# A change to a kernel

A Trainium2 kernel in raw Bass. Each change is traced through the code before it is run; then its result is given, and at the end why.

## The inputs

From the reference program:

~~~python
kernel_name = 'mk_prb_d1_jaxref_r4_421ae0'
_drawn_inputs = setup_inputs
def setup_inputs(seed: int=0):
    np.random.seed(seed)
    _w = jnp.asarray
    def _L0_attn_setup():
        import jax, jax.numpy as jnp
        import numpy as np
        D_MODEL = 256
        N_HEADS = 16
        HEAD_DIM = D_MODEL // N_HEADS
        BUCKET = 64
        key = jax.random.key(seed)
        k1, k2, k3 = jax.random.split(key, 3)
        B, T = (4, 1024)
        x = jax.random.normal(k1, (B, T, D_MODEL), dtype=jnp.float32)
        W_qkv = jax.random.normal(k2, (3 * D_MODEL, D_MODEL), dtype=jnp.float32) * D_MODEL ** (-0.5)
        W_out = jax.random.normal(k3, (D_MODEL, D_MODEL), dtype=jnp.float32) * D_MODEL ** (-0.5)
        return {'x': x, 'W_qkv': W_qkv, 'W_out': W_out}
    _L0_attn_in = _L0_attn_setup()
    def _L0_ffn_setup():
        import jax, jax.numpy as jnp
        import numpy as np
        BLOCK = 16
        _GRID = jnp.array([0.0, 0.5, 1.0, 1.5, 2.0, 3.0, 4.0, 6.0], dtype=jnp.float32)
        _MID = jnp.array([0.25, 0.75, 1.25, 1.75, 2.5, 3.5, 5.0], dtype=jnp.float32)
        def fp4_quant_dequant(x):
            shape = x.shape
            xb = x.reshape(shape[:-1] + (shape[-1] // BLOCK, BLOCK))
            scale = jnp.max(jnp.abs(xb), axis=-1, keepdims=True) / 6.0
            scale = jnp.maximum(scale, jnp.float32(1e-12))
            xn = xb / scale
            idx = jnp.searchsorted(_MID, jnp.abs(xn))
            q = _GRID[idx] * jnp.sign(xn) * scale
            return q.reshape(shape)
        def fp4_linear(x, w):
            xq = fp4_quant_dequant(x)
            wq = fp4_quant_dequant(w)
            return jnp.einsum('bsk,nk->bsn', xq, wq)
        key = jax.random.key(seed)
        k1, k2, k3, k4 = jax.random.split(key, 4)
        H, I = (256, 704)
        x = jax.random.normal(k1, (4, 1024, H), dtype=jnp.float32)
        w_gate = jax.random.normal(k2, (I, H), dtype=jnp.float32) * 0.02
        w_up = jax.random.normal(k3, (I, H), dtype=jnp.float32) * 0.02
        w_down = jax.random.normal(k4, (H, I), dtype=jnp.float32) * 0.02
        return {'x': x, 'w_gate': w_gate, 'w_up': w_up, 'w_down': w_down}
    _L0_ffn_in = _L0_ffn_setup()
    _d = {'L0_attn_x': _L0_attn_in['x'], 'L0_attn_W_qkv': _L0_attn_in['W_qkv'], 'L0_attn_W_out': _L0_attn_in['W_out'], 'L0_ffn_w_gate': _L0_ffn_in['w_gate'], 'L0_ffn_w_up': _L0_ffn_in['w_up'], 'L0_ffn_w_down': _L0_ffn_in['w_down']}
    _x0 = _d['L0_attn_x']
    _d['L0_attn_x'] = jax.random.normal(jax.random.fold_in(jax.random.key(seed), 1), (8, 2048, 256), dtype=_x0.dtype)
    del _x0
    return _d
def setup_inputs(seed=0):
    import zlib
    import numpy as np
    out = dict(_drawn_inputs(seed))
    spreads = {}
    factors = {}
    for name, (base, spread) in spreads.items():
        noise = np.random.default_rng([zlib.crc32(name.encode()), seed]).standard_normal(out[name].shape)
        drawn = base * np.exp(spread * noise) if base else spread * noise
        out[name] = jnp.asarray(drawn.astype(out[name].dtype))
    for name, factor in factors.items():
        out[name] = (out[name] * factor).astype(out[name].dtype)
    return out
~~~

## The kernel

This version passes the check below. Parts that the changes do not touch are left out, as marked.

~~~python
import concourse.bass as bass
from concourse import mybir
from contextlib import ExitStack
def linear_attention_fp4_ffn_block(nc, x, wqkv_t, wout_t, wgate, wup, wdown, out):
    fp32, fp16, bf16, i32, u16 = mybir.dt.float32, mybir.dt.float16, mybir.dt.bfloat16, mybir.dt.int32, mybir.dt.uint16
    ALU = mybir.AluOpType
    ACT = mybir.ActivationFunctionType
    AX = mybir.AxisListType
    ABSMAX = bass.bass_isa.ReduceOp.absmax
    P = 128
    NTOK, D = x.shape
    NT = NTOK // P
    NP = NT // 2
    HEADS, HD = 16, 16
    BUCKET = 64
    SEQ = 2048
    SEQ_TILES = SEQ // BUCKET
    KC = D // P
    HG = 2
    HH = HEADS // (2 * HG)
    VW = HH * HD
    CW = VW + HH
    SW = CW + HH
    F = wgate.shape[0]
    FH = F // 2
    BL = 16
    XB, FB = D // BL, F // BL
    HT = 2 * F // P
    FC = F // P
    FR = F - FC * P
    WR = 8
    WP = F // WR
    XS = 2.0 ** 11
    EPS = 1e-5
    SIX = 1.0 / 6.0
    TINY = 1e-12
    MSQ = float((0.185 * 2.0 ** 22) ** 0.5)
    MROUND = 563.0 * 8192.0 + 4096.0
    SIX_TIE = SIX * (1.0 + 2.5 * 2.0 ** -23)
    TIE = 1.0 - 2.0 ** -22
# ... lines 41 to 47 stand in the diff
        def sb(name, shape, dt=fp32):
            return ctx.enter_context(nc.sbuf_tensor(name, shape, dt))
        def pb(name):
            return ctx.enter_context(nc.psum_tensor(name, [P, 512], fp32))
        def sem(name):
            return ctx.enter_context(nc.semaphore(name))
        raw_qkv = sb("raw_qkv", [P, KC, 3 * D])
        raw_out = sb("raw_out", [P, KC, D])
        raw_gate = sb("raw_gate", [WP, WR, D])
        raw_up = sb("raw_up", [WP, WR, D])
        raw_down = sb("raw_down", [P, KC, F])
        w_qkv = sb("w_qkv", [P, 2, KC, 3 * D], fp16)
        w_out = sb("w_out", [P, 2, KC, D], fp16)
        w_gate = sb("w_gate", [P, 2, KC, F], fp16)
        w_up = sb("w_up", [P, 2, KC, F], fp16)
        w_down_cat = sb("w_down_cat", [P, HT, D], fp16)
# ... lines 64 to 69 left out
        q_cols = sb("q_cols", [P, KC, 3 * F], fp16)
# ... lines 71 to 82 left out
        ident16 = sb("ident16", [P, P], fp16)
# ... lines 84 to 89 left out
        xring = sb("xring", [P, XCH, 2, D])
# ... lines 91 to 118 left out
        xq_s = sb("xq_s", [P, 2, 2, D], fp16)
        xqt = sb("xqt", [P, 2, 2, D], fp16)
# ... lines 121 to 132 left out
        hq_s = q_flat[:, 0:4 * F].rearrange("p (t k) -> p t k", t=2)
        hqt = q_flat[:, 4 * F:4 * F + 2 * HT * P].rearrange("p (t m k) -> p t m k", t=2, k=P)
# ... lines 135 to 142 left out
        tr16 = trp[:, 0:2 * P].bitcast(fp16)
# ... lines 144 to 168 left out
        q_max = sem("q_max")
        q_shift = sem("q_shift")
        q_exp = sem("q_exp")
        kv_done = sem("kv_done")
        qt_tr = sem("qt_tr")
        qt_done = sem("qt_done")
        ctx_done = sem("ctx_done")
        snap_done = sem("snap_done")
        num_done = sem("num_done")
        att_step = sem("att_step")
        att_tr = sem("att_tr")
        att_split = sem("att_split")
# ... lines 181 to 195 stand in the diff
        x_dram = x.rearrange("(q s n t p) d -> q n s p t d", s=2, t=2, p=BUCKET, n=SEQ_TILES // 2)
        out_dram = out.rearrange("(q s n t p) d -> q n s p t d", s=2, t=2, p=BUCKET, n=SEQ_TILES // 2)
        def after(t, per=1, nth=None):
            nth = per if nth is None else nth
# ... lines 200 to 205 stand in the diff
            return not isinstance(t, int) or 0 <= t < NT
        def pairs_of(ap):
            return ap.rearrange("p (o b i) -> p o b i", o=1, i=1).broadcast_to([P, BL // 2, ap.shape[1], 2])
        def twice(ap):
            return ap.rearrange("p (b i) -> p b i", i=1).broadcast_to([P, ap.shape[1], 2])
        def over_pairs(ap):
            return ap.rearrange("p (o c) -> p o c", o=1).broadcast_to([P, BL // 2, ap.shape[1]])
        block = ctx.enter_context(nc.Block())
        @block.sync
        def _(sp):
            step_rows = WP // (BL // 2)
            for done, dst, src in ((w_in[0], raw_gate, wgate), (w_in[1], raw_up, wup)):
                rows = src.rearrange("(o i p b) k -> o p b i k", i=2, p=step_rows, b=WR // 2)
                for o in range(BL // 2):
                    sp.dma_start(dst[o * step_rows:(o + 1) * step_rows, :, :].rearrange("p (b i) k -> p b i k", i=2),
                                 rows[o]).then_inc(done, 16)
            for done, dst, src in ((w_in[2], raw_down, wdown.rearrange("(c p) k -> p c k", p=P)),
                                   (w_in[3], raw_qkv, wqkv_t.rearrange("(c p) n -> p c n", p=P)),
                                   (w_in[4], raw_out, wout_t.rearrange("(c p) n -> p c n", p=P))):
                sp.dma_start(dst[:, :, :], src).then_inc(done, 16)
            SP_N = SEQ_TILES // 2
            halves = [slice(s * BUCKET, (s + 1) * BUCKET) for s in range(2)]
            def load(q, n):
# ... lines 229 to 261 stand in the diff
            nc.gpsimd.memset(ident32[:, :], 0.0).then_inc(pool_zero, 1)
            nc.gpsimd.memset(mask[:, :, :], 1.0).then_inc(pool_zero, 1)
            nc.gpsimd.memset(neg_half[:, :], -0.5).then_inc(pool_zero, 1)
            nc.gpsimd.memset(zeros16[:, :], 0.0).then_inc(pool_zero, 1)
            nc.gpsimd.memset(vaug[:, :, :, :, :, :], 0.0).then_inc(pool_zero, 1)
            nc.gpsimd.memset(var_mul[:, :], 1.0 / D * XS ** -2).then_inc(pool_zero, 1)
            nc.gpsimd.memset(var_add[:, :], EPS * XS ** -2).then_inc(pool_zero, 1)
            pool.wait_ge(pool_zero, 7)
            nc.gpsimd.affine_select(out=ident32[:, :], in_=ident32[:, :], compare_op=ALU.not_equal, fill=1.0,
                                    base=0, pattern=[[-1, P]], channel_multiplier=1).then_inc(pool_zero, 1)
            for i, (cols, pat) in enumerate(((mask[:, :, 0:VW].rearrange("p f (h e) -> p f h e", e=HD), [[-VW, 2], [-HD, HH], [0, HD]]),
                                             (mask[:, :, VW:CW], [[-VW, 2], [-HD, HH]]))):
                nc.gpsimd.affine_select(out=cols, in_=cols, compare_op=ALU.is_ge, fill=0.0, base=0,
                                        pattern=pat, channel_multiplier=1).then_inc(pool_zero, 1)
                pool.wait_ge(pool_zero, 9 + 2 * i)
                nc.gpsimd.affine_select(out=cols, in_=cols, compare_op=ALU.is_ge, fill=0.0, base=HD - 1,
                                        pattern=[[-step, n] for step, n in pat], channel_multiplier=-1).then_inc(pool_zero, 1)
            pool.wait_ge(pool_zero, 12)
            nc.gpsimd.tensor_copy(ident16[:, :], ident32[:, :]).then_inc(consts, 1)
# ... lines 281 to 284 left out
            nc.gpsimd.tensor_tensor(minus16[:, :], zeros16[:, 0:P], ident16[:, :], ALU.subtract).then_inc(minus_ready, 1)
# ... lines 286 to 290 left out
            def rstd_of(t, par):
# ... lines 292 to 294 left out
                if begun(t - 2):
# ... lines 296 to 308 left out
            def step(n, d):
                k, par, odd = 2 * n + d, d, 1 - d
# ... lines 311 to 313 left out
            for n, (w, dst) in enumerate(((raw_qkv, w_qkv), (raw_out, w_out))):
# ... lines 315 to 328 left out
            with pool.Fori(2, NP - 2) as n:
                for d in range(2):
                    step(n, d)
            for n in range(NP - 2, NP + 2):
# ... lines 333 to 335 left out
        def _(act):
# ... lines 337 to 339 left out
            def high_rows(m):
                act.wait_ge(mat_step[m], 9)
                nc.scalar.activation(q_rows[0:WP, m, 0, :].rearrange("p (x b i) -> p x b i", i=2, b=XB),
                                     mat_mid[m][:, :].rearrange("p (x i b) -> p x b i", i=2, b=XB), ACT.Copy).then_inc(mat_hi[m], 1)
            def copy_rows(m):
                for part in range(2):
                    for c in range(KC):
# ... lines 347 to 349 left out
                        nc.scalar.activation((w_gate, w_up)[m][:, part, c, :].rearrange("k (p r) -> k r p", r=WR),
                                             src.rearrange("k (r p) -> k r p", r=WR), ACT.Copy).then_inc(prep_ev, 1)
            def mean_waits(n, d):
# ... lines 353 to 356 left out
                if begun(t - 1):
                    act.wait_ge(squares_done, after(t - 1))
                if begun(t - 2):
                    act.wait_ge(rstd_step, after(t - 2, 4))
            def mean_of(n, d):
# ... lines 362 to 364 left out
                nc.scalar.activation(scratch[:, :], xring[:, (n + d // 2) % XCH, d % 2, :], ACT.Copy, scale=-1.0 / D,
# ... lines 366 to 370 left out
            def squares_of(n, d):
# ... lines 372 to 374 left out
                nc.scalar.activation(scratch[:, :], xring[:, (n + d // 2) % XCH, d % 2, :], ACT.Square,
                                     bias=neg_mean[:, d % 2, :], accum_out=squares[:, d % 2, :])\
                    .then_inc(squares_done, 1)
            def normalise_waits(t):
# ... lines 379 to 381 left out
                if begun(t - 2):
                    act.wait_ge(xnt_tr, after(t - 2))
                if begun(t - 2):
                    act.wait_ge(xq_step, after(t - 2, 8, 6))
            def normalise(n, d):
                if not is_tile(2 * n + d):
                    return
                nc.scalar.activation(xn[:, d % 2, :], xring[:, (n + d // 2) % XCH, d % 2, :], ACT.Identity,
                                     bias=shift[:, d % 2, :], scale=rstd[:, d % 2, :]).then_inc(xn_done, 1)
            def split_xnt(t, par, part):
                if not is_tile(t):
                    return
                act.wait_ge((xnt_tr, xnt_less)[part], after(t))
                if part == 0 and begun(t - 2):
                    act.wait_ge(qkv_done, after(t - 2))
                nc.scalar.activation(xnt[:, par, part, :], tr32, ACT.Copy).then_inc(xnt_split, 1)
            def exp_k(t, par):
# ... lines 399 to 404 left out
                for s in range(2):
                    rows = slice(s * BUCKET, (s + 1) * BUCKET)
                    nc.scalar.activation(vaug[rows, par, :, :, s, 0:VW].rearrange("p g f e -> p (g f) e"),
                                         kv[rows, D:2 * D].rearrange("p (o e) -> p o e", e=VW), ACT.Copy,
                                         scale=2.0 ** -19).then_inc(kv_done, 1)
            def exp_q(t, par):
# ... lines 411 to 413 left out
                if begun(t - 2):
                    act.wait_ge(qt_tr, after(t - 2))
                nc.scalar.activation(qexp[:, par, :], qsh[:, par, :], ACT.Exp, scale=c_q[:, :]).then_inc(q_exp, 1)
            def copy_qt(t, par):
                if not is_tile(t):
                    return
                act.wait_ge(qt_tr, after(t))
                if begun(t - 2):
                    act.wait_ge(num_done, after(t - 2))
                nc.scalar.activation(qt[:, par, :], tr32, ACT.Copy).then_inc(qt_done, 1)
            def split_att(t, par, part):
                if not is_tile(t):
                    return
                act.wait_ge((att_tr, att_less)[part], after(t))
# ... lines 428 to 441 stand in the diff
                act.wait_ge(gu_done, after(t, 2, half + 1))
                if begun(t - 1):
# ... lines 444 to 478 stand in the diff
            step(-2, 0)
            step(-2, 1)
            for n, (w, dst) in enumerate(((raw_qkv, w_qkv), (raw_out, w_out))):
                act.wait_ge(factors, 8)
                nc.scalar.activation(dst[:, 0, :, :], w[:, :, :], ACT.Copy, scale=wscale[:, n:n + 1]).then_inc(proj_hi, 1)
                nc.scalar.activation(w[:, :, :], w[:, :, :], ACT.Copy, scale=wscale[:, n:n + 1]).then_inc(proj_hi, 1)
            step(-1, 0)
            high_rows(0)
            magic_w(2)
            copy_rows(0)
            high_rows(1)
# ... lines 490 to 492 left out
            for i, (dst, parts) in enumerate(((w_down_cat[:, 0:4, :], P), (w_down_cat[:, 4:8, :], P),
# ... lines 494 to 497 left out
                nc.scalar.activation(dst, src.rearrange("k (m n) -> k m n", n=D), ACT.Copy).then_inc(prep_ev, 1)
# ... lines 499 to 501 left out
            with act.Fori(2, NP - 2) as n:
                for d in range(2):
                    step(n, d)
            for n in range(NP - 2, NP + 2):
# ... lines 506 to 508 left out
        def _(dve):
# ... lines 510 to 559 left out
            def shift_q(t, par):
# ... lines 561 to 563 left out
                if begun(t - 2):
# ... lines 565 to 569 left out
            def snapshot(t):
# ... lines 571 to 573 left out
                if begun(t - 1):
# ... lines 575 to 579 left out
            def attention(t, par, part):
# ... lines 581 to 583 left out
                if part == 0:
                    dve.wait_ge(num_done, after(t))
                    if begun(t - 1):
# ... lines 587 to 595 left out
                if part == 3:
                    dve.wait_ge(att_step, after(t, 4, 3))
                    if begun(t - 2):
# ... lines 599 to 603 left out
            def gate_h(t, half, par):
# ... lines 605 to 607 left out
                if begun(t - 1):
# ... lines 609 to 612 left out
            def times_up(t, half, par):
# ... lines 614 to 616 left out
                if begun(t - 2):
                    dve.wait_ge(hq_step, after(t - 2, 14, 8))
                nc.vector.tensor_tensor(h[:, par, half * FH:(half + 1) * FH], ga[:, half, :],
                                        unit[(par + half) % 2][1][:, 0:FH], ALU.mult).then_inc(h_done, 1)
            def block_max_h(t, par):
# ... lines 622 to 624 left out
                nc.vector.tensor_reduce(hblk[:, 0, :], h[:, par, :].rearrange("p (o b i) -> p b o i", b=FB, i=2), AX.XY, ALU.max,
                                        apply_absolute_value=True).then_inc(hq_step, 1)
            def block_max_x(t, par):
# ... lines 628 to 630 left out
                nc.vector.tensor_reduce(xblk[:, 0, :], xn[:, par, :].rearrange("p (b j) -> p b j", j=BL), AX.X, ALU.max,
                                        apply_absolute_value=True).then_inc(xq_step, 1)
            def block_scales(t, par, u, upar):
                do_h, do_x = is_tile(t), is_tile(u)
                if do_x:
                    dve.wait_ge(xq_step, after(u, 8, 1))
                    nc.vector.tensor_scalar(xblk[:, 1, :], xblk[:, 0, :], SIX_TIE * 2.0 ** 11, XS * TINY * 2.0 ** 11, ALU.mult, ALU.max)\
                        .then_inc(xq_step, 1)
                if do_h:
                    dve.wait_ge(hq_step, after(t, 14, 1))
                    nc.vector.tensor_scalar(hblk[:, 1, :], hblk[:, 0, :], SIX_TIE, h_floor[:, :], ALU.mult, ALU.max)\
                        .then_inc(hq_step, 1)
                if do_x:
                    dve.wait_ge(xq_step, after(u, 8, 2))
                    nc.vector.reciprocal(xblk[:, 2, :], xblk[:, 1, :]).then_inc(xq_step, 1)
                if do_h:
                    dve.wait_ge(hq_step, after(t, 14, 2))
                    nc.vector.tensor_reduce(hrow[:, 0, :], hblk[:, 1, :], AX.X, ALU.max).then_inc(hq_step, 1)
                if do_h:
                    nc.vector.reciprocal(hblk[:, 2, :], hblk[:, 1, :]).then_inc(hq_step, 1)
                    dve.wait_ge(hq_step, after(t, 14, 3))
                    nc.vector.tensor_scalar(hrow[:, 1, :], hrow[:, 0, :], 2.0 ** -23, None, ALU.mult)\
                        .then_inc(hq_step, 1)
                if do_x:
                    nc.vector.tensor_copy(xs_hi[:, :].rearrange("p (b i) -> p b i", i=2), twice(xblk[:, 1, :])).then_inc(xq_step, 1)
                if do_h:
                    dve.wait_ge(hq_step, after(t, 14, 5))
                    nc.vector.reciprocal(hrow[:, 2, :], hrow[:, 1, :]).then_inc(hq_step, 1)
                if do_x:
                    dve.wait_ge(xq_step, after(u, 8, 4))
                    nc.vector.tensor_tensor(xs_lo[:, :].rearrange("p (b i) -> p b i", i=2), twice(xblk[:, 1, :]),
                                            xs_hi[:, :].rearrange("p (b i) -> p b i", i=2), ALU.subtract).then_inc(xq_step, 1)
                if do_h:
                    dve.wait_ge(hq_step, after(t, 14, 6))
                    nc.vector.tensor_scalar(hs_hi[:, :].rearrange("p (b i) -> p b i", i=2), twice(hblk[:, 1, :]), hrow[:, 2, :], None, ALU.mult)\
                        .then_inc(hq_step, 1)
            def over_scales_h(t, par):
                if not is_tile(t):
                    return
                dve.wait_ge(hq_step, after(t, 14, 4))
                if begun(t - 1):
                    dve.wait_ge(hq_step, after(t - 1, 14, 9))
                rows = lambda ap: ap.rearrange("p (o b i) -> p o b i", b=FB, i=2)
                nc.vector.tensor_tensor(rows(hv[:, :]), rows(h[:, par, :]), pairs_of(hblk[:, 2, :]), ALU.mult)\
                    .then_inc(hq_step, 1)
            def over_scales_x(t, par):
                if not is_tile(t):
                    return
                dve.wait_ge(xq_step, after(t, 8, 3))
                if begun(t - 1):
                    dve.wait_ge(xq_round, after(t - 1, 3, 1))
                nc.vector.tensor_tensor(xv[:, :].rearrange("p (o b i) -> p o b i", b=XB, i=2),
                                        xn[:, par, :].rearrange("p (b o i) -> p o b i", b=XB, i=2),
                                        pairs_of(xblk[:, 2, :]), ALU.mult).then_inc(xq_step, 1)
            def round_h(t, part):
                if not is_tile(t):
                    return
                if part == 0:
                    dve.wait_ge(hq_step, after(t, 14, 8))
                    nc.vector.tensor_scalar(hw[:, :], hv[:, :].bitcast(u16)[:, 1:2 * F:2], 1, None, ALU.bitwise_or)\
                        .then_inc(hq_step, 1)
                if part == 1:
                    dve.wait_ge(hq_step, after(t, 14, 9))
                    nc.vector.tensor_scalar(hu[:, :], hw[:, :].bitcast(bf16), 2.0 ** -14, None, ALU.mult)\
                        .then_inc(hq_step, 1)
                if part == 2:
                    dve.wait_ge(hq_step, after(t, 14, 10))
                    if begun(t - 1):
                        dve.wait_ge(hq_step, after(t - 1, 14))
                    nc.vector.tensor_scalar(hq[:, :], hu[:, :].bitcast(u16), GRID16, -GRID16, ALU.add, ALU.add)\
                        .then_inc(hq_step, 1)
            def round_x(t, part):
                if not is_tile(t):
                    return
                if part == 0:
                    dve.wait_ge(xq_step, after(t, 8, 6))
# ... lines 707 to 709 left out
                    dve.wait_ge(xq_round, after(t, 3, 1))
                    nc.vector.tensor_scalar(xu[:, :], xw[:, :].bitcast(bf16), 2.0 ** -3, None, ALU.mult)\
                        .then_inc(xq_round, 1)
                if part == 2:
                    dve.wait_ge(xq_round, after(t, 3, 2))
                    if begun(t - 1):
                        dve.wait_ge(xq_step, after(t - 1, 8))
                    nc.vector.tensor_scalar(xq[:, :], xu[:, :].bitcast(u16), GRID16, -GRID16, ALU.add, ALU.add)\
                        .then_inc(xq_round, 1)
            def scale_h(t, par, part):
                if not is_tile(t):
                    return
# ... lines 722 to 728 stand in the diff
                if not is_tile(t):
                    return
                rows = lambda ap: ap.rearrange("p (o c) -> p o c", c=2 * XB)
# ... lines 732 to 738 stand in the diff
                    .then_inc(xq_step, 1)
            def row_factor(t, par):
                if not is_tile(t):
                    return
                dve.wait_ge(hq_step, after(t, 14, 7))
                nc.vector.scalar_tensor_tensor(hs_lo[:, :].rearrange("p (b i) -> p b i", i=2), twice(hblk[:, 1, :]), hrow[:, 2, :],
                                               hs_hi[:, :].rearrange("p (b i) -> p b i", i=2), ALU.mult,
                                               ALU.subtract).then_inc(hq_step, 1)
                if begun(t - 2):
                    dve.wait_ge(o_step, after(t - 2, 2))
                nc.vector.tensor_scalar(c_row[:, par, :], hrow[:, 1, :], c_d[:, :], None, ALU.mult)\
                    .then_inc(c_row_done, 1)
            def add_up(n, d, part):
                t = 2 * n + d
                if not is_tile(t):
                    return
                here = xring[:, (n + d // 2) % XCH, d % 2, :]
                if part == 0:
                    dve.wait_ge(proj_done, after(t))
                    if begun(t - 2):
                        dve.wait_ge(o_step, after(t - 2, 2))
                    nc.vector.scalar_tensor_tensor(osum[:, d % 2, :], attp, c_o[:, :], here, ALU.mult, ALU.add)\
                        .then_inc(o_step, 1)
                else:
                    dve.wait_ge(o_step, after(t, 2, 1))
                    dve.wait_ge(c_row_done, after(t))
                    nc.vector.scalar_tensor_tensor(here, downp, c_row[:, d % 2, :], osum[:, d % 2, :], ALU.mult,
# ... lines 766 to 773 stand in the diff
                over_scales_h(k - 1, odd)
                shift_q(k + 1, odd)
                add_up(n, d - 3, 0)
                round_h(k - 1, 0)
                over_scales_x(k + 2, par)
                round_h(k - 1, 1)
                add_up(n, d - 3, 1)
                round_h(k - 1, 2)
                gate_h(k, 0, par)
                row_factor(k - 1, odd)
                round_x(k + 2, 0)
                times_up(k, 0, par)
                round_x(k + 2, 1)
                attention(k, par, 0)
                scale_h(k - 1, odd, 0)
                scale_h(k - 1, odd, 1)
# ... lines 790 to 847 left out
            down = [mat_mid[2][:, c * F:(c + 1) * F].rearrange("p (o i b) -> p o b i", i=2, b=FB) for c in range(KC)]
            cols = lambda c, i: q_cols[:, c, i * F:(i + 1) * F].rearrange("p (o b i) -> p o b i", i=2, b=FB)
            for i in range(2):
                for c in range(KC):
                    nc.vector.tensor_copy(cols(c, i), down[c]).then_inc(mat_hi[2], 1)
            dve.wait_ge(mat_hi[2], KC)
            for c in range(KC):
# ... lines 855 to 859 left out
            with dve.Fori(2, NP - 2) as n:
                for d in range(2):
                    step(n, d)
            for n in range(NP - 2, NP + 2):
# ... lines 864 to 866 left out
        def _(pe):
            pe.wait_ge(consts, 7)
            pe.wait_ge(minus_ready, 1)
            def clear_context():
                nc.tensor.matmul(ctxp[:, 0:2 * HG * CW], zeros16[:, 0:P], zeros16[:, :], start=True, stop=True,
                                 skip_group_check=True).then_inc(ctx_done, 1)
            def three_passes(outs, stat_hi, stat_lo, hi, lo, first, last):
                for o, m in zip(outs, hi):
                    nc.tensor.matmul(o, stat_hi, m, start=first, stop=False)
                for o, m in zip(outs, lo):
                    nc.tensor.matmul(o, stat_hi, m, start=False, stop=False)
                for o, m in zip(outs, hi):
                    end = nc.tensor.matmul(o, stat_lo, m, start=False, stop=last)
                return end
            def transpose_xn(t, par):
# ... lines 882 to 893 stand in the diff
                last.then_inc(xnt_tr, 1)
            def less_xn(t, par):
                if not is_tile(t):
                    return
                pe.wait_ge(xnt_split, after(t, 2, 1))
                nc.tensor.matmul(tr32, minus16[:, :], xnt[:, par, 0, :], start=False, stop=True, skip_group_check=True)\
                    .then_inc(xnt_less, 1)
            def project_qkv(t, par):
                if not is_tile(t):
                    return
                pe.wait_ge(xnt_split, after(t, 2))
                if begun(t - 2):
                    pe.wait_ge(h_done, after(t - 2, 2, 1))
                outs = (unit[par][0][:, :], unit[par][1][:, 0:D])
                for c in range(KC):
                    hi, lo = ((w_qkv[:, s, c, D:3 * D], w_qkv[:, s, c, 0:D]) for s in range(2))
                    last = three_passes(outs, xnt[:, par, 0, c * P:(c + 1) * P], xnt[:, par, 1, c * P:(c + 1) * P],
                                        hi, lo, c == 0, c == KC - 1)
                last.then_inc(qkv_done, 1)
            def transpose_q(t, par):
                if not is_tile(t):
# ... lines 915 to 922 stand in the diff
                last.then_inc(qt_tr, 1)
            def bucket(t, par, clears):
                if not is_tile(t):
                    return
                pe.wait_ge(snap_done, after(t))
                pe.wait_ge(qt_done, after(t))
                if begun(t - 1):
                    pe.wait_ge(att_step, after(t - 1, 4))
                for g in range(HG):
                    for s in range(2):
                        rows = slice(s * BUCKET, (s + 1) * BUCKET)
                        last = nc.tensor.matmul(nump[rows, g * 2 * SW:(g + 1) * 2 * SW],
                                                qt[:, par, g * P + s * BUCKET:g * P + (s + 1) * BUCKET],
                                                snap[:, g, s, :, :].rearrange("p f c -> p (f c)"), start=True, stop=True)
                last.then_inc(num_done, 1)
                if clears:
                    clear_context()
                    return
                pe.wait_ge(kv_done, after(t, 3))
                for g in range(HG):
                    for f in range(2):
                        last = nc.tensor.matmul(ctxp[f * VW:(f + 1) * VW, g * 2 * CW:(g + 1) * 2 * CW],
                                                kexp[:, par, g * P + f * VW:g * P + (f + 1) * VW],
                                                vaug[:, par, g, f, :, :].rearrange("p s c -> p (s c)"),
                                                start=False, stop=False, skip_group_check=True)
                last.then_inc(ctx_done, 1)
            def transpose_att(t, par):
# ... lines 950 to 958 stand in the diff
                last.then_inc(att_tr, 1)
            def less_att(t, par):
                if not is_tile(t):
                    return
# ... lines 963 to 982 stand in the diff
                elif 0 in chunks:
                    pe.wait_ge(q_shift, after(t + 1))
                    pe.wait_ge(kv_done, after(t + 1, 3))
                cols = slice(half * FH, (half + 1) * FH)
                for c in chunks:
                    hi, lo = ((w_gate[:, s, c, cols], w_up[:, s, c, cols]) for s in range(2))
                    last = three_passes((gate[:, 0:FH], up[:, 0:FH]), xqt[:, par, 0, c * P:(c + 1) * P],
# ... lines 990 to 1011 stand in the diff
                pe.wait_ge(att_split, after(t, 2))
                if begun(t - 1):
                    pe.wait_ge(o_step, after(t - 1, 2))
                for c in range(KC):
                    three_passes((attp,), att_t[:, par, 0, c * P:(c + 1) * P], att_t[:, par, 1, c * P:(c + 1) * P],
                                 (w_out[:, 0, c, :],), (w_out[:, 1, c, :],), c == 0, c == KC - 1)
# ... lines 1018 to 1024 stand in the diff
                        nc.tensor.matmul(downp, hqt[:, par, m, :], w_down_lo[:, m, :], start=False, stop=False)
                nc.tensor.matmul(downp, hqt[0:FR, par, FC, :], w_down_lo[0:FR, FC, :], start=False, stop=True)\
# ... lines 1027 to 1048 stand in the diff
            step(-2, 1)
            step(-1, 0)
            for n in range(2):
                if n == 1:
                    pe.wait_ge(proj_lo, 1)
                    step(-1, 1)
                for part in range(2):
                    pe.wait_ge((mat_hi, mat_lo)[part][n], 1)
                    for c in range(KC):
                        i = n * 4 + part * 2 + c
                        if i > 3:
                            pe.wait_ge(prep_ev, i - 3)
                        bank = prep_banks[i % 4][:, :].bitcast(fp16)
                        for r in range(WR):
                            last = nc.tensor.transpose(bank[:, r * WP:(r + 1) * WP],
                                                       q_rows[0:WP, n, part, r * D + c * P:r * D + (c + 1) * P],
                                                       ident16[0:WP, 0:WP])
                        last.then_inc(prep_tr, 1)
            pe.wait_ge(mat_hi[2], 2 * KC)
            lo0 = 2 * F
            for i, starts in enumerate(([m * P for m in range(0, 4)], [m * P for m in range(4, 8)],
                                        [m * P for m in range(8, 11)], [lo0 + m * P for m in range(0, 4)],
                                        [lo0 + 4 * P], [lo0 + 5 * P])):
                if i == 3:
                    pe.wait_ge(mat_lo[2], KC)
# ... lines 1074 to 1076 left out
                for m, at in enumerate(starts):
                    for c in range(KC):
                        last = nc.tensor.transpose(bank[0:width, m * D + c * P:m * D + (c + 1) * P],
                                                   q_cols[:, c, at:at + width], ident16[:, :])
                last.then_inc(prep_tr, 1)
            pe.wait_ge(proj_lo, 2)
            pe.wait_ge(prep_ev, 14)
            seq_pairs = SEQ_TILES // 2
# ... lines 1085 to 1087 left out
            with pe.Fori(2, seq_pairs - 1) as n:
                for d in range(2):
                    step(n, d)
            with pe.Fori(1, NT // SEQ_TILES) as s:
                for d in range(2):
                    step(s * seq_pairs - 1, d, ends=(d == 1))
                with pe.Fori(0, seq_pairs - 1) as m:
                    for d in range(2):
                        step(s * seq_pairs + m, d)
            for n in range(NP - 1, NP + 1):
                for d in range(2):
                    step(n, d)
def kernel(L0_attn_x, L0_attn_W_qkv, L0_attn_W_out, L0_ffn_w_gate, L0_ffn_w_up, L0_ffn_w_down):
# ... lines 1101 to 1103 left out
    B, T, D = L0_attn_x.shape
# ... lines 1105 to 1125 left out
~~~

## The check

Each version is built for the chip and then run in the instruction-level simulator with its race detector on. The run must end, and the outputs must be finite and agree with the reference within bounds. A version can fail by a data race, a semaphore race, a deadlock, NaN or inf, wrong values, a read of memory that it has not written, or a refusal by the build. The simulator fills memory that was never written with NaN and refuses most reads of bytes that still belong to an earlier tile.

## Change 1, to the kernel above

~~~diff
--- before.py
+++ after.py
@@ -41,7 +41,8 @@
     UNTIE = 1.0 - 2.5 * 2.0 ** -23
     GRID16 = 1.5 * 2.0 ** 32
     XCH = 8
-    STORE_LAG = 4
+    STORE_LAG = 3
+    LOAD_LEAD = 4
     MATRICES = (("gate", WP, WR * D), ("up", WP, WR * D), ("down", P, KC * F))
     ctx = ExitStack()
     with ctx:
@@ -181,15 +182,14 @@
         att_less = sem("att_less")
         xq_step = sem("xq_step")
         xq_round = sem("xq_round")
-        xq_tr = sem("xq_tr")
-        xqt_done = sem("xqt_done")
+        xqt_done = [sem(f"xqt_done{par}") for par in range(2)]
         gu_done = sem("gu_done")
         tanh_done = sem("tanh_done")
         ga_done = sem("ga_done")
         h_done = sem("h_done")
         hq_step = sem("hq_step")
-        hq_tr = sem("hq_tr")
-        hqt_done = sem("hqt_done")
+        sp_turn = sem("sp_turn")
+        hqt_done = [sem(f"hqt_done{par}") for par in range(2)]
         c_row_done = sem("c_row_done")
         proj_done = sem("proj_done")
         o_step = sem("o_step")
@@ -200,6 +200,8 @@
             if isinstance(t, int):
                 return 0 if t < 0 else NT * per if t >= NT else t * per + nth
             return t * per + nth
+        def turned(t, par):
+            return t * 8 + (16 - 8 * par)
         def begun(t):
             return not isinstance(t, int) or t >= 0
         def is_tile(t):
@@ -229,33 +231,74 @@
                 i = q * SP_N + n
                 if not isinstance(i, int) or i >= 1:
                     sp.wait_ge(x_in, i * 32)
+                sp.sem_inc(sp_turn, 1)
                 if not isinstance(i, int) or i >= XCH:
                     sp.wait_ge(x_out, (i - XCH + 1) * 32)
+                sp.sem_inc(sp_turn, 1)
                 for s in range(2):
                     sp.dma_start(xring[halves[s], n % XCH, :, :], x_dram[q, n, s]).then_inc(x_in, 16)
             def store(q, n):
                 i = q * SP_N + n
                 if not isinstance(i, int) or i >= 1:
                     sp.wait_ge(x_out, i * 32)
+                sp.sem_inc(sp_turn, 1)
                 sp.wait_ge(o_step, (i + 1) * 4)
+                sp.sem_inc(sp_turn, 1)
                 for s in range(2):
                     sp.dma_start(out_dram[q, n, s], xring[halves[s], n % XCH, :, :]).then_inc(x_out, 16)
-            for n in range(XCH):
+            def turn_xq(t, par):
+                if not is_tile(t):
+                    return
+                sp.wait_ge(xq_step, after(t, 8))
+                sp.sem_inc(sp_turn, 1)
+                if begun(t - 2):
+                    sp.wait_ge(gu_done, after(t - 2, 2))
+                sp.sem_inc(sp_turn, 1)
+                sp.dma_start_transpose(xqt[:, par, :, :].rearrange("p s (c k) -> p (s c) k", k=P),
+                                       xq_s[:, par, :, :].rearrange("p s k -> p (s k)")).then_inc(xqt_done[par], 16)
+            def turn_h(t, par):
+                if not is_tile(t):
+                    return
+                sp.wait_ge(hq_step, after(t, 14))
+                sp.sem_inc(sp_turn, 1)
+                if begun(t - 2):
+                    sp.wait_ge(proj_done, after(t - 2))
+                sp.sem_inc(sp_turn, 1)
+                sp.dma_start_transpose(hqt[:, par, :, :], hq_s[:, par, :]).then_inc(hqt_done[par], 16)
+            def turn(i):
+                for d in range(2):
+                    turn_xq(2 * i + d + 1, 1 - d)
+                    turn_h(2 * i + d - 1, 1 - d)
+            def pair(q, n, loads=True, stores=True):
+                turn(q * SP_N + n)
+                if loads:
+                    load(*((q, n + LOAD_LEAD) if not isinstance(n, int) or n + LOAD_LEAD < SP_N else (q + 1, n + LOAD_LEAD - SP_N)))
+                if stores:
+                    store(*((q, n - STORE_LAG) if not isinstance(n, int) or n >= STORE_LAG else (q - 1, n - STORE_LAG + SP_N)))
+            last = NT // SEQ_TILES - 1
+            for n in range(LOAD_LEAD):
                 load(0, n)
-                if n >= STORE_LAG:
-                    store(0, n - STORE_LAG)
-            with sp.Fori(XCH, SP_N) as n:
-                load(0, n)
-                store(0, n - STORE_LAG)
-            with sp.Fori(1, NT // SEQ_TILES) as q:
+            turn(-1)
+            for n in range(STORE_LAG):
+                pair(0, n, stores=False)
+            for n in range(STORE_LAG, 2 * LOAD_LEAD):
+                pair(0, n)
+            with sp.Fori(2 * LOAD_LEAD, SP_N - LOAD_LEAD) as n:
+                pair(0, n)
+            with sp.Fori(1, last) as q:
+                for n in range(SP_N - LOAD_LEAD, SP_N):
+                    pair(q - 1, n)
                 for n in range(STORE_LAG):
-                    load(q, n)
-                    store(q - 1, SP_N - STORE_LAG + n)
-                with sp.Fori(STORE_LAG, SP_N) as n:
-                    load(q, n)
-                    store(q, n - STORE_LAG)
+                    pair(q, n)
+                with sp.Fori(STORE_LAG, SP_N - LOAD_LEAD) as n:
+                    pair(q, n)
+            for n in range(SP_N - LOAD_LEAD, SP_N):
+                pair(last - 1, n)
+            for n in range(SP_N):
+                pair(last, n, loads=(n < SP_N - LOAD_LEAD))
+            turn(NP)
             for n in range(SP_N - STORE_LAG, SP_N):
-                store(NT // SEQ_TILES - 1, n)
+                store(last, n)
             sp.wait_ge(x_out, NP * 32)
         @block.gpsimd
         def _(pool):
@@ -428,14 +471,6 @@
                 if part == 0 and begun(t - 2):
                     act.wait_ge(proj_done, after(t - 2))
                 nc.scalar.activation(att_t[:, par, part, :], tr32, ACT.Copy).then_inc(att_split, 1)
-            def copy_xqt(t, par):
-                if not is_tile(t):
-                    return
-                act.wait_ge(xq_tr, after(t))
-                if begun(t - 2):
-                    act.wait_ge(gu_done, after(t - 2, 2))
-                nc.scalar.activation(xqt[:, par, :, :], tr16.rearrange("p (s k) -> p s k", s=2), ACT.Copy)\
-                    .then_inc(xqt_done, 1)
             def tanh_gate(t, half, par):
                 if not is_tile(t):
                     return
@@ -444,35 +479,22 @@
                     act.wait_ge(ga_done, after(t - 1, 2, half + 1))
                 nc.scalar.activation(th[:, half, :], unit[(par + half) % 2][0][:, 0:FH], ACT.Tanh, scale=c_g[:, :])\
                     .then_inc(tanh_done, 1)
-            def copy_hqt(t, par, fill):
-                if not is_tile(t):
-                    return
-                m0, m1 = 4 * fill, min(4 * fill + 4, HT)
-                act.wait_ge(hq_tr, after(t, 3, fill + 1))
-                if begun(t - 2):
-                    act.wait_ge(proj_done, after(t - 2))
-                nc.scalar.activation(hqt[:, par, m0:m1, :], tr16[:, 0:(m1 - m0) * P]
-                                     .rearrange("p (m k) -> p m k", k=P), ACT.Copy).then_inc(hqt_done, 1)
             def step(n, d):
                 k, par, odd = 2 * n + d, d, 1 - d
-                copy_hqt(k - 2, par, 0)
                 split_att(k - 1, odd, 0)
                 exp_k(k + 1, odd)
                 split_att(k - 1, odd, 1)
-                copy_hqt(k - 2, par, 1)
-                copy_hqt(k - 2, par, 2)
                 exp_q(k + 1, odd)
                 tanh_gate(k, 0, par)
                 split_xnt(k + 2, par, 0)
                 normalise_waits(k + 3)
                 mean_waits(n, d + 4)
+                split_xnt(k + 2, par, 1)
                 tanh_gate(k, 1, par)
-                split_xnt(k + 2, par, 1)
-                copy_qt(k + 1, odd)
                 normalise(n, d + 3)
                 mean_of(n, d + 4)
                 squares_wait(k + 4)
-                copy_xqt(k + 1, odd)
+                copy_qt(k + 1, odd)
                 squares_of(n, d + 4)
             magic_w(0)
             magic_w(1)
@@ -722,7 +744,7 @@
                 rows = lambda ap: ap.rearrange("p (o c) -> p o c", c=2 * FB)
                 dve.wait_ge(hq_step, after(t, 14, 12))
                 if begun(t - 2):
-                    dve.wait_ge(hq_tr, after(t - 2, 3))
+                    dve.wait_ge(hqt_done[par], turned(t - 2, par))
                 nc.vector.tensor_tensor(rows(hq_s[:, par, part * F:(part + 1) * F]), rows(hq[:, :].bitcast(fp16)),
                                         over_pairs((hs_hi, hs_lo)[part][:, :]), ALU.mult).then_inc(hq_step, 1)
             def scale_x(t, par):
@@ -732,7 +754,7 @@
                 dve.wait_ge(xq_round, after(t, 3))
                 dve.wait_ge(xq_step, after(t, 8, 5))
                 if begun(t - 2):
-                    dve.wait_ge(xq_tr, after(t - 2))
+                    dve.wait_ge(xqt_done[par], turned(t - 2, par))
                 nc.vector.tensor_tensor(rows(xq_s[:, par, 0, :]), rows(xq[:, :].bitcast(fp16)), over_pairs(xs_hi[:, :]), ALU.mult)\
                     .then_inc(xq_step, 1)
                 nc.vector.tensor_tensor(rows(xq_s[:, par, 1, :]), rows(xq[:, :].bitcast(fp16)), over_pairs(xs_lo[:, :]), ALU.mult)\
@@ -766,8 +788,8 @@
                                                    ALU.add).then_inc(o_step, 1)
             def step(n, d):
                 k, par, odd = 2 * n + d, d, 1 - d
+                scale_x(k + 1, odd)
                 block_max_x(k + 2, par)
-                scale_x(k + 1, odd)
                 block_max_h(k - 1, odd)
                 block_scales(k - 1, odd, k + 2, par)
                 max_q(k + 1, odd)
@@ -882,12 +904,12 @@
                 if not is_tile(t):
                     return
                 pe.wait_ge(xn_done, after(t))
-                if begun(t - 4):
-                    pe.wait_ge(hqt_done, after(t - 4, 3))
+                if begun(t - 3):
+                    pe.wait_ge(att_split, after(t - 3, 2))
+                elif begun(t - 2):
+                    pe.wait_ge(qt_done, after(t - 2))
                 elif t > 0:
                     pe.wait_ge(xnt_split, after(t - 1, 2))
-                    pe.wait_ge(xqt_done, after(t - 2))
-                    pe.wait_ge(att_split, after(t - 3, 2))
                 for c in range(KC):
                     last = nc.tensor.matmul(tr32[:, c * P:(c + 1) * P], xn[:, par, c * P:(c + 1) * P], ident32[:, :],
                                             start=(c == 0), stop=False, is_transpose=True, skip_group_check=True)
@@ -915,8 +937,8 @@
                     return
                 pe.wait_ge(q_exp, after(t))
                 pe.wait_ge(xnt_split, after(t + 1, 2))
-                if begun(t - 3):
-                    pe.wait_ge(hqt_done, after(t - 3, 3))
+                if begun(t - 2):
+                    pe.wait_ge(att_split, after(t - 2, 2))
                 for c in range(KC):
                     last = nc.tensor.transpose(tr32[:, c * P:(c + 1) * P], qexp[:, par, c * P:(c + 1) * P],
                                                ident32[:, :])
@@ -950,9 +972,7 @@
                 if not is_tile(t):
                     return
                 pe.wait_ge(att_step, after(t, 4))
-                if begun(t - 1):
-                    pe.wait_ge(hqt_done, after(t - 1, 3, 1))
-                pe.wait_ge(xqt_done, after(t + 1))
+                pe.wait_ge(qt_done, after(t + 1))
                 for c in range(KC):
                     last = nc.tensor.matmul(tr32[:, c * P:(c + 1) * P], att[:, par, c * P:(c + 1) * P], ident32[:, :],
                                             start=(c == 0), stop=False, is_transpose=True, skip_group_check=True)
@@ -963,20 +983,11 @@
                 pe.wait_ge(att_split, after(t, 2, 1))
                 nc.tensor.matmul(tr32, minus16[:, :], att_t[:, par, 0, :], start=False, stop=True, skip_group_check=True)\
                     .then_inc(att_less, 1)
-            def transpose_xq(t, par):
-                if not is_tile(t):
-                    return
-                pe.wait_ge(xq_step, after(t, 8))
-                pe.wait_ge(qt_done, after(t))
-                for i in range(2 * KC):
-                    last = nc.tensor.transpose(tr16[:, i * P:(i + 1) * P],
-                                               xq_s[:, par, i // KC, (i % KC) * P:(i % KC + 1) * P], ident16[:, :])
-                last.then_inc(xq_tr, 1)
             def gate_up(t, half, par, chunks=range(KC)):
                 if not is_tile(t):
                     return
                 gate, up = unit[(par + half) % 2]
-                pe.wait_ge(xqt_done, after(t))
+                pe.wait_ge(xqt_done[par], turned(t, par))
                 if half == 0:
                     if begun(t - 1) and 0 in chunks:
                         pe.wait_ge(h_done, after(t - 1, 2))
@@ -990,22 +1001,6 @@
                                         xqt[:, par, 1, c * P:(c + 1) * P], hi, lo, c == 0, c == KC - 1)
                 if KC - 1 in chunks:
                     last.then_inc(gu_done, 1)
-            def transpose_h(t, par, fill):
-                if not is_tile(t):
-                    return
-                pe.wait_ge(hq_step, after(t, 14))
-                if fill == 0:
-                    pe.wait_ge(xqt_done, after(t + 2))
-                    if begun(t - 1):
-                        pe.wait_ge(hqt_done, after(t - 1, 3))
-                else:
-                    pe.wait_ge(hqt_done, after(t, 3, fill))
-                if fill == 1:
-                    pe.wait_ge(att_split, after(t + 1, 2))
-                for i, m in enumerate(range(4 * fill, min(4 * fill + 4, HT))):
-                    last = nc.tensor.transpose(tr16[:, i * P:(i + 1) * P], hq_s[:, par, m * P:(m + 1) * P],
-                                               ident16[:, :])
-                last.then_inc(hq_tr, 1)
             def project_att(t, par):
                 if not is_tile(t):
                     return
@@ -1018,7 +1013,7 @@
             def project_h(t, par):
                 if not is_tile(t):
                     return
-                pe.wait_ge(hqt_done, after(t, 3))
+                pe.wait_ge(hqt_done[par], turned(t, par))
                 for m in range(HT):
                     nc.tensor.matmul(downp, hqt[:, par, m, :], w_down_cat[:, m, :], start=(m == 0), stop=False)
                     if m < FC:
@@ -1027,22 +1022,17 @@
                     .then_inc(proj_done, 1)
             def step(n, d, ends=False):
                 k, par, odd = 2 * n + d, d, 1 - d
-                transpose_h(k - 2, par, 0)
                 project_qkv(k + 1, odd)
                 transpose_att(k - 1, odd)
                 bucket(k, par, ends)
                 less_att(k - 1, odd)
-                gate_up(k, 0, par, (0,))
-                transpose_h(k - 2, par, 1)
-                gate_up(k, 0, par, (1,))
-                transpose_h(k - 2, par, 2)
+                gate_up(k, 0, par)
+                transpose_xn(k + 2, par)
                 gate_up(k, 1, par, (0,))
-                transpose_xn(k + 2, par)
+                less_xn(k + 2, par)
                 gate_up(k, 1, par, (1,))
-                less_xn(k + 2, par)
                 transpose_q(k + 1, odd)
                 project_att(k - 2, par)
-                transpose_xq(k + 1, odd)
                 project_h(k - 2, par)
             clear_context()
             step(-2, 0)
~~~

### Trace

1. The hunks, in order.
- Constants: `STORE_LAG` goes from 4 to 3, and `LOAD_LEAD = 4` is new.
- Semaphores: `xq_tr` and `hq_tr` go. `xqt_done` and `hqt_done` become one per parity. `sp_turn` is new.
- `turned(t, par)` is new.
- SP: loads, stores and two DMA transposes (`xq_s`→`xqt`, `hq_s`→`hqt`) run under a new loop nest.
- ACT: `copy_xqt` and `copy_hqt` go; `split_xnt(…,1)` and `copy_qt` move.
- DVE: `scale_h` and `scale_x` wait on DMA completion; `scale_x` moves before `block_max_x`.
- PE: `transpose_xq` and `transpose_h` go, the waits guarding `tr32` change, and the step is reordered.

2. Numbers. Tokens are 8·2048, so NT=128, NP=64, SEQ_TILES=32, SP_N=16 and `last`=3. F=704 and HT=11.

3. Does `turned` match the DMA counts? Parity 0: t=0 gives 16, t=2 gives 32, t=126 gives 1024. Parity 1: t=1 gives 8+8=16, t=3 gives 32, t=127 gives 1024. Each parity has 64 DMAs of 16, so the figures agree.

4. Could two DMAs on one such semaphore be in flight together, so that a mixed count meets a wait? The Trainium skill's DMA page says only the full count means the data landed, and warns about shared semaphores. `turn_xq(t)` first does `sp.wait_ge(gu_done, after(t - 2, 2))`; those matmuls waited for the whole of `turned(t-2)`. `turn_h` waits `proj_done` of t-2, likewise behind `hqt_done`. So one is in flight per semaphore.

5. Are two transposes in flight together dangerous? The same page restricts that corruption to different descriptor streams. Both transposes are issued from SP, so there is one stream.

6. Operands. `xqt[:, par]` is [128, 4, 128] from [128, 512]; `hqt[:, par]` is [128, 11, 128] from [128, 1408]. They are fp16, destined for SBUF, with 128 partitions, on an HWDGE engine. Block (s c) has the layout `xqt[:, par, 0, c*P:(c+1)*P]` expects, and block m that of `hqt[:, par, m, :]`. The builder's own checks on this call are not printed.

7. SP loops. Loads 0..3 go first. `turn(-1)` gives only `turn_xq(0, 0)`. Pairs 0..2 load 4..6; pairs 3..7 load 7..11 and store 0..4; the loop 8..11 loads 12..15 and stores 5..8. For q=1, pairs 12..15 of sequence 0 load (1,0..3) and store 9..12; pairs 0..2 of sequence 1 load 4..6 and store (0,13..15); 3..11 load 7..15 and store 0..8. After q=2, pairs (2,12..15) and (3,0..15) follow, loads stopping at n=11. `turn(64)` gives `turn_h(127, 1)`, and stores 13..15 finish. Every pair and tile occurs once.

8. Ring reuse. Load i+4 at pair i waits `x_out >= (i-3)*32`, that is stores through i-4, the same slot modulo 8. Store i-4 was issued one pair earlier. Load 8 at pair 4 needs store 0, issued at pair 3. No read of the old slot remains.

9. Does SP's in-order queue close a cycle? At step k SP waits for `scale_x(k+1)` and `scale_h(k-1)`, both in DVE step k, and for `gu_done(k-1)` and `proj_done(k-3)`, both from PE step k-1. PE step k needs `xqt(k)` and `hqt(k-2)`, issued at SP step k-1. DVE step k needs `xqt(k-1)` and `hqt(k-3)`, from SP step k-2. Store i-3 needs `add_up` through tile 2i-5, which DVE does in step 2i-2. ACT step pair n needs x pair n+2, loaded at SP pair n-2. Every edge points backwards.

10. Is the SP wait `xq_step >= 8t+8` exact? With `block_max_x(k+2)` first, its increment would make the count reach 8 after only one of the two `scale_x` writes. The moved `scale_x(k+1)` now raises 6 to 8 before that increment. The moved line is therefore what makes this wait cover both halves. `hq_step` counts 1..12, then 13 and 14 from `scale_h`, so 14 covers both.

11. `tr32`, a single PSUM bank. PE order in step k: att(k-1), less_att, xn(k+2), less_xn, q(k+1). `transpose_xn(k+2)` waits `att_split(k-1, 2)`; t=2 waits `qt_done(0)`; t=1 waits `xnt_split(0,2)`; t=0 has no predecessor in this code. `transpose_q(k+1)` waits `xnt_split(k+2, 2)` and `att_split(k-1, 2)`. `transpose_att(k-1)` waits `qt_done(k)`, clamped to NT for t=127. Each writer follows the previous reader's completion.

12. ACT against PE. `split_xnt(k+2,1)` now precedes `tanh_gate(k,1)`. It needs `less_xn`, which follows `gate_up(k,1,(0,))`; that needs `q_shift(k+1)` and `kv_done(k+1,3)`, both satisfied by ACT work before it and the early DVE `shift_q`. `tanh_gate(k,1)` then meets the second chunk. `copy_qt` after `squares_wait` delays only `qt_done`, which PE needs in the next step. The printed lines show no dependency of Pool's statistics on `copy_qt`, though some of Pool's lines are left out.

13. Orders that the removed copies supplied. `gate_up(k,0)` overwrites the bank of `gate_up(k-1,1)`: `h_done(k-1,2)` covers it, being behind `tanh` and both DVE reads. Half 1 follows `q_shift` and `kv_done`. `split_xnt` part 0 retains `qkv_done(t-2)`; `split_att` part 0 retains `proj_done(t-2)`. `xq_s` and `hq_s` are rewritten only after the DMA's full count.

14. `hqt` lies in `q_flat`, which may alias preparation data. Can the first DMA overtake the preparation reads? `turn_h(0)` waits for `hq_step`, hence h(0), hence `gate_up(0)`, which PE issues after every preparation transpose; matmuls complete in order. So the DMA comes after. Whether `prep_banks` contains `trp` is left out. Preparation transposes that follow `step(-1,1)` no longer have PE's earlier wait for `qt_done(0)` in front of them. The old step also left `copy_xqt(0)` reading `tr16` there with no wait printed, so the printed lines give no evidence of that sharing.

15. Weighing. No printed line leaves a buffer, count or queue open. The riskiest new access is the SP transpose reading `xq_s` and writing `xqt`; `sp.wait_ge(xq_step, after(t, 8))` with the moved `scale_x`, and the `gu_done` wait, close it. The remaining doubt is the builder's handling of the transpose call and the unseen preparation banks. The forecast is a pass.

Verdict before the run: it passes the check (chance of passing: 82 in 100).

### Result

The version passed the check. It also gave the right result on a Trainium2 chip.

## Why change 1 passed

A near version failed with a data race:

~~~text
RaceCondition: Single-core race (core 0)
READ(xq_s) without proper synchronization with prior op WRITE(xq_s) which is DVE instruction #52, but this READ is only synchronized with DVE instructions through #51. The current op is SDMA packets on HWDGE queue of SP (qSPDynamicHW) engines 0,1,2,3,4,5,6,7,8,9,10,11,12,13,14,15 (#27 on engine 0).
Prior Instruction I-2680 : DVE TensorTensor out=[dt.float16@xq_s_set+256:[[1024, 128], [1, 256]]] in=[dt.float16@xq_set:[[256, 128], [1, 256]], dt.float16@xs_lo_set:[[32, 128], [0, 8], [1, 32]]] op=AluOpType.mult  update:S[xq_step]++1
[cut]
~~~

From that version to this one (the hunks that bear on the fault; 8 others are left out):

~~~diff
--- before.py
+++ after.py
@@ -753,5 +755,5 @@
                 dve.wait_ge(xq_step, after(t, 8, 5))
                 if begun(t - 2):
-                    dve.wait_ge(xqt_done, after(t - 2) * 16)
+                    dve.wait_ge(xqt_done[par], turned(t - 2, par))
                 nc.vector.tensor_tensor(rows(xq_s[:, par, 0, :]), rows(xq[:, :].bitcast(fp16)), over_pairs(xs_hi[:, :]), ALU.mult)\
                     .then_inc(xq_step, 1)
@@ -787,6 +789,6 @@
             def step(n, d):
                 k, par, odd = 2 * n + d, d, 1 - d
+                scale_x(k + 1, odd)
                 block_max_x(k + 2, par)
-                scale_x(k + 1, odd)
                 block_max_h(k - 1, odd)
                 block_scales(k - 1, odd, k + 2, par)
~~~

The easiest place to break is the new reader of `xq_s`. SP waits `sp.wait_ge(xq_step, after(t, 8))`, which is 8t+8, before the transpose DMA. `xq_step` is a plain count, and in step k DVE raises it for two tiles: 7 and 8 of tile k+1 in `scale_x`, and 1 to 6 of tile k+2, the first of them in `block_max_x`.

The near version has `block_max_x(k + 2, par)` first. Its increment takes the place of one `scale_x` increment, so 8t+8 is reached after the high-half write alone. The message shows this: the unsynchronised WRITE at `xq_s_set+256` reads `xs_lo_set`, so it is the second write of parity 0, and the DMA's READ is covered only through DVE #51, one short of #52. With `scale_x(k + 1, odd)` first, 8t+8 means both halves. The rule comes from the code's counts and the message.

The old order also stood in the kernel before the change. There `transpose_xq` additionally had `pe.wait_ge(qt_done, after(t))`. `qt_done` follows `q_shift(k+1)`, which DVE issues after `scale_x`, so that wait very likely covered the second write. The move to SP dropped it.

The near version's single `xqt_done`, waited on as `after(t - 2) * 16`, could also mix two DMAs in flight; that failure was not run. Parity semaphores remove it here.

The trace in hindsight. Step 10 decided it: it recounted `xq_step`, found that the moved `scale_x(k+1)` raises it from 6 to 8 before the increment of `block_max_x(k+2)`, and named the exact failure the near version shows. Step 4 closed the mixing of two DMAs on one semaphore.

Step 6 left the builder's checks on the transpose call open, and the build settles that. Step 14 rested partly on left-out lines about `prep_banks` and `q_flat`; the race detector reported nothing there in this run, and the chip's result was right.

To carry over. When a reader of a shared step counter moves to another engine and loses a companion wait, recount which increments of neighbouring tiles can come before the last write it needs.
